# A change to a kernel

A Trainium2 kernel in raw Bass. Each change is traced through the code before it is run; then its result is given, and at the end why.

## The inputs

From the reference program:

~~~python
kernel_name = 'mk_audio_tower_d1_tok_audfeat512_r4_e2ca60'
~~~

The reference program's inputs, by name, type and shape:

~~~text
x: float32 [32, 750, 32]
L0_tok_W: float32 [128, 512]
L0_tok_b: float32 [128]
L0_attn_init_states: float32 [4, 64]
L0_attn_A: float32 [64, 64]
L0_attn_B: float32 [128, 256]
L0_attn_C: float32 [256, 128]
L0_attn_D: float32 [128, 128]
L0_ffn_gate_w: float32 [8, 128]
L0_ffn_biases: float32 [8]
L0_ffn_w1: float32 [8, 128, 256]
L0_ffn_w3: float32 [8, 128, 256]
L0_ffn_w2: float32 [8, 256, 128]
L0_ffn_sw1: float32 [128, 256]
L0_ffn_sw3: float32 [128, 256]
L0_ffn_sw2: float32 [256, 128]
~~~

## The kernel

This version passes the check below. Parts that the changes do not touch are left out, as marked.

~~~python
import math
from contextlib import ExitStack
import concourse.bass as bass
from concourse import mybir
F32 = mybir.dt.float32
BF16 = mybir.dt.bfloat16
I32 = mybir.dt.int32
U32 = mybir.dt.uint32
ALU = mybir.AluOpType
ACT = mybir.ActivationFunctionType
AX_X = mybir.AxisListType.X
P = 128
RING = 4
class Tile:
    def __init__(self, rnd, j, ring=RING):
        self.index = j if isinstance(rnd, int) else rnd * ring + j
        self.slot = j % ring
        self.turn = rnd + j // ring
        self.static = isinstance(rnd, int)
def wait_for(eng, sem, count):
    if isinstance(count, int) and count <= 0:
        return
    eng.wait_ge(sem, count)
def audio_tower_kernel(nc, x, tok_w, tok_b, init_states, a_mat, b_mat, c_mat, d_mat, gate_w, gate_b,
                       w1, w3, w2, sw1, sw3, sw2, out):
    B, T, F = x.shape
    D, PF = tok_w.shape
    HEADS, DH = init_states.shape
    E, _, HID = w1.shape
    STRIDE = PF // F // 2
    CH = STRIDE * F
    L = (T - 2 * STRIDE) // STRIDE + 1
    STEPS = P // B
    TILES = L // STEPS
    NH = CH // P
    NPAIR = HEADS * DH // P
    REGION = 1 << (TILES * P + 2 * P - 1).bit_length()
    RTILES = REGION // P
    RW = P + 4
    XR = 16
    WORD = 8
    NT = 2 * TILES + E - 1
    TOKENS = TILES * P
    PAD_RADIX = 1 << (TOKENS).bit_length()
    COLS = -(-(NT + 2) // WORD) * WORD
    EARLY = TILES * 12 // 23
    SPANS = [(n * EARLY // 4, (n + 1) * EARLY // 4) for n in range(4)] + [(EARLY, EARLY + 4), (EARLY + 4, EARLY + 8), (EARLY + 8, TILES)]
    assert D == P and B * STEPS == P and TILES * STEPS == L and CH == NH * P and NPAIR * P == HEADS * DH
    E2 = math.exp(2.0)
    EPS = 1e-5
    with ExitStack() as ctx:
        def sb(name, shape, dt=F32):
            return ctx.enter_context(nc.sbuf_tensor(name, shape, dt))
        def ps(name, shape, dt=F32):
            return ctx.enter_context(nc.psum_tensor(name, shape, dt))
        def sem(name):
            return ctx.enter_context(nc.semaphore(name))
        ident = sb("ident", [P, P])
# ... lines 59 to 61 left out
        w_raw = sb("w_raw", [P, PF])
        w_turned = sb("w_turned", [P, PF])
        wT = sb("wT", [P, 2 * NH, P])
        tok_b_bc = sb("tok_b_bc", [P, D])
        gate_b_bc = sb("gate_b_bc", [P, E])
        ad = sb("ad", [P, P])
        adT = sb("adT", [P, P])
        a2d = sb("a2d", [P, P])
        b_sb = sb("b_sb", [P, NPAIR, P])
        bT = sb("bT", [P, NPAIR, P])
        ba = sb("ba", [P, NPAIR, P])
        c_sb = sb("c_sb", [P, NPAIR, D])
        d_sb = sb("d_sb", [P, D])
        gate_raw = sb("gate_raw", [E, D])
        gateT = sb("gateT", [P, E])
        x0 = sb("x0", [P, NPAIR])
        xin = sb("xin", [P, L + 1, CH // STEPS])
        xT = sb("xT", [P, NH, (L + 1) * B])
        u = sb("u", [P, RING, D])
        uT = sb("uT", [P, RING, B + P])
        XT = sb("XT", [P, RING, NPAIR, P])
        xs = sb("xs", [P, NPAIR * P])
        xsT = sb("xsT", [P, NPAIR, P])
        send = sb("send", [P, TILES, 2, RW])
        tag_all = sb("tag_all", [P, TILES, 2], I32)
# ... lines 87 to 107 left out
        oh = sb("oh", [P, E], BF16)
        base = sb("base", [P, E])
        ranked = sb("ranked", [P, E])
        junk = sb("junk", [P, 2, E])
# ... lines 112 to 145 left out
        yin = xin[:, 0:L, :].rearrange("p (k j c) f -> p k j (c f)", k=TILES, j=2)
        rows_bank = ps("rows_bank", [P, 512])
        tok_ps = ps("tok_ps", [P, 512])
        uT_ps = ps("uT_ps", [P, 512])
        V_ps = ps("V_ps", [P, NPAIR, 256])
        xtok_ps = ps("xtok_ps", [P, 512])
        xsT_ps = ps("xsT_ps", [P, NPAIR, 256])
        y_ps = ps("y_ps", [P, 512])
        n_ps = ps("n_ps", [P, 512])
        up_ps = (tok_ps, y_ps)
        down_ps = (uT_ps, n_ps)
        rows_ps = (xtok_ps, rows_bank)
        hidT_ps = (V_ps[:, :, :].rearrange("p a b -> p (a b)"), xsT_ps[:, :, :].rearrange("p a b -> p (a b)"))
        shared_up_ps = hidT_ps
        shared_down_ps = rows_ps
        V = V_ps[:, :, 0:P]
        XSP = xsT_ps[:, :, 0:P]
        routed = nc.dram_tensor("routed", [E * REGION + P, RW], F32, kind="Internal").ap()
        results = nc.dram_tensor("results", [2 * TOKENS, D], F32, kind="Internal").ap()
        names = ("waits_passed w_loaded w_turned tok_b_loaded small_loaded late_loaded table_warm consts_made ad_zeroed "
                 "set_done set_copied set_vec "
                 "tok_done uT_done even_done odd_done xtok_done xsT_done y_done nT_done gate_done rank_done "
                 "xT_ready uT_copied even_copied odd_copied xsT_copied nT_copied std1_ready std2_ready "
                 "h_ready stats1_ready mom1_ready inv1_ready u_ready rowmax_ready rowinv_ready xs_ready "
                 "h2_ready stats2_ready mom2_ready inv2_ready xn_ready shift2_ready "
                 "biased_ready scores_read top_ready topi_ready pick_ready oh_ready "
                 "ranked_ready rank_read pickrank_ready slots_ready out_stored "
                 "ffn_loaded spare_padded pads_ready padded tables_made table_ready sig_ready prob_ready "
                 "sup_done sact_ready shid_ready sout_done sadded up_done act_ready hid_ready w_placed out_done yo_ready "
                 "xgT_done xgT_copied mid_ready fin_ready").split()
        S = type("S", (), {n: sem(n) for n in names})
        sent_back = [sem(f"sent_back{i}") for i in range(XR)]
        xg_loaded = [sem(f"xg_loaded{i}") for i in range(XR)]
        yin_loaded = {span: sem(f"yin_loaded{span[0]}") for span in SPANS}
        X_GROUPS = [(0, 5), (5, 9), (9, 13), (13, 17)] + [(n, min(n + 16, L + 1)) for n in range(17, L + 1, 16)]
        x_loaded = [sem(f"x_loaded{i}") for i in range(len(X_GROUPS))]
        scattered = [sem(f"scattered{i}") for i in range(RING)]
        by_quarter = x[:, 0:(L + 1) * STRIDE, :].rearrange("b (n g s) f -> g b n (s f)", g=STEPS, s=NH)
        CONSTS = 18
        ROW_RADIX = RTILES * E
        TOWER_LOOP = (RING, 2, 5, 2)
        block = ctx.enter_context(nc.Block())
        def run_steps(eng, step, last, loop=TOWER_LOOP, start=0):
            ring, first, end, shift = loop
            for s in range(start, first * ring + shift):
                step(0, s)
            with eng.Fori(first, end) as rnd:
                for s in range(shift, shift + ring):
                    step(rnd, s)
            for s in range(end * ring + shift, last + 1):
                step(0, s)
        def unrolled_steps(step, first, last):
            for s in range(first, last + 1):
                step(0, s)
        def wait_alone(eng, sem, count):
            wait_for(eng, sem, count)
            if not isinstance(count, int):
                eng.sem_inc(S.waits_passed, 1)
        def tile(rnd, s, lag, tiles=TILES, ring=RING):
            if isinstance(rnd, int) and not 0 <= s - lag < tiles:
                return None
            return Tile(rnd, s - lag, ring)
        def load_word(eng, w):
            return eng.value_load(expert_words[0:1, w:w + 1], min_val=0, max_val=E ** WORD - 1)
        def expert(k, in_words):
            return in_words[(k + 2) // WORD] // E ** ((k + 2) % WORD) % E
        def store_tile(eng, k):
            eng.dma_start(out.rearrange("b (k c) d -> k c b d", c=STEPS)[k], h2_all[:, k, :]).then_inc(S.out_stored, 16)
        @block.sync
        def _(sp):
            def load(group):
                n0, n1 = X_GROUPS[group]
                for g in range(STEPS):
                    sp.dma_start(xin[g * B:(g + 1) * B, n0:n1, :], by_quarter[g, :, n0:n1, :]).then_inc(x_loaded[group], 16)
            load(0)
            sp.dma_start(w_raw[:], tok_w).then_inc(S.w_loaded, 16)
            load(1)
            sp.dma_start(tok_b_bc[:], tok_b.unsqueeze(0).to_broadcast([P, D])).then_inc(S.tok_b_loaded, 16)
            load(2)
            sp.wait_ge(S.ad_zeroed, 1)
            for hp in range(2):
                sp.dma_start(ad[hp * DH:(hp + 1) * DH, hp * DH:(hp + 1) * DH], a_mat).then_inc(S.small_loaded, 16)
            sp.dma_start(b_sb[:, :, :], b_mat.rearrange("d (q m) -> d q m", q=NPAIR)).then_inc(S.small_loaded, 16)
            sp.dma_start(gate_raw[:], gate_w).then_inc(S.small_loaded, 16)
            sp.dma_start(x0[:], init_states.rearrange("h d -> (h d)").rearrange("(q p) -> p q", p=P), allow_slow_non_contiguous=True).then_inc(S.small_loaded, 16)
            load(3)
            sp.dma_start(gate_b_bc[:], gate_b.unsqueeze(0).to_broadcast([P, E])).then_inc(S.late_loaded, 16)
            sp.dma_start(c_sb[:, :, :], c_mat.rearrange("(q p) d -> p q d", p=P)).then_inc(S.late_loaded, 16)
            sp.dma_start(d_sb[:], d_mat).then_inc(S.late_loaded, 16)
            for group in range(4, len(X_GROUPS)):
                load(group)
            sp.dma_start(sw13[:, 0, :], sw1).then_inc(S.ffn_loaded, 16)
            sp.dma_start(sw13[:, 1, :], sw3).then_inc(S.ffn_loaded, 16)
            sp.dma_start(sw2_sb[:, :, :], sw2.rearrange("(q p) d -> p q d", p=P)).then_inc(S.ffn_loaded, 16)
            sp.dma_start(w_all[:, :, 0:HID], w1.rearrange("e p h -> p e h")).then_inc(S.ffn_loaded, 16)
            sp.dma_start(w_all[:, :, HID:2 * HID], w3.rearrange("e p h -> p e h")).then_inc(S.ffn_loaded, 16)
            for q in range(2):
                sp.dma_start(w_all[:, :, 2 * HID + q * D:2 * HID + (q + 1) * D], w2[:, q * P:(q + 1) * P, :].rearrange("e p d -> p e d")).then_inc(S.ffn_loaded, 16)
            sp.wait_ge(S.consts_made, CONSTS)
            sp.dma_start(routed[E * REGION - P:E * REGION, :], pad_row[:]).then_inc(S.spare_padded, 16)
            sp.wait_ge(S.pads_ready, 1)
# ... lines 247 to 270 left out
            for k0, k1 in SPANS:
                sp.dma_start(yin[:, k0:k1, :, :], by_tile[:, k0:k1, :, :]).then_inc(yin_loaded[k0, k1], 16)
            for k in range(TILES):
                sp.wait_ge(S.fin_ready, k + 1)
                store_tile(sp, k)
            sp.wait_ge(S.out_stored, 16 * TILES)
        @block.gpsimd
        def _(pool):
            pool.memset(ad[:], 0.0).then_inc(S.ad_zeroed, 1)
            pool.memset(ident[:], 0.0).then_inc(S.consts_made, 1)
            pool.memset(tri[:], 1.0).then_inc(S.consts_made, 1)
            pool.memset(ones[:], 1.0).then_inc(S.consts_made, 1)
            pool.iota(iota8[:], [[1, E]], base=0, channel_multiplier=0, allow_small_or_imprecise_dtypes=True).then_inc(S.consts_made, 1)
            pool.iota(base[:], [[REGION, E]], base=0, channel_multiplier=0, allow_small_or_imprecise_dtypes=True).then_inc(S.consts_made, 1)
            pool.memset(uT[:, 0, 0:B], 0.0).then_inc(S.consts_made, 1)
            pool.memset(XT[:, RING - 1, :, :], 0.0).then_inc(S.consts_made, 1)
            pool.iota(tag_all[:, :, :], [[2 * P, TILES], [1, 2]], base=0, channel_multiplier=2).then_inc(S.consts_made, 1)
            pool.iota(tile_no[:], [[1, COLS]], base=-2, channel_multiplier=0, allow_small_or_imprecise_dtypes=True).then_inc(S.consts_made, 1)
            pool.iota(region_at[:], [[REGION, E]], base=0, channel_multiplier=0, allow_small_or_imprecise_dtypes=True).then_inc(S.consts_made, 1)
            pool.memset(upto[:, :, :], 1.0).then_inc(S.consts_made, 1)
            pool.memset(pad_row[:], 0.0).then_inc(S.consts_made, 1)
            pool.memset(send[:, :, :, D:RW].rearrange("p t j a -> p (t j) a"), 0.0).then_inc(S.consts_made, 1)
            pool.wait_ge(S.consts_made, 13)
            pool.iota(pad_row[:, D:D + 1].bitcast(I32), [[0, 1]], base=2 * TOKENS, channel_multiplier=0).then_inc(S.consts_made, 1)
            pool.tensor_copy(send[:, :, :, D:D + 1].bitcast(I32).rearrange("p t j a -> p t (j a)"), tag_all[:, :, :]).then_inc(S.consts_made, 1)
            pool.affine_select(out=upto[:, :, :], in_=upto[:, :, :], compare_op=ALU.is_ge, fill=0.0, base=0,
                               pattern=[[1, E], [-1, E]], channel_multiplier=0).then_inc(S.consts_made, 1)
            pool.affine_select(out=ident[:], in_=ident[:], compare_op=ALU.not_equal, fill=1.0, base=0,
                               pattern=[[-1, P]], channel_multiplier=1).then_inc(S.consts_made, 1)
            pool.affine_select(out=tri[:], in_=tri[:], compare_op=ALU.is_gt, fill=0.0, base=0,
                               pattern=[[1, P]], channel_multiplier=-1).then_inc(S.consts_made, 1)
            for k in range(TILES):
                pool.wait_ge(S.xn_ready, k + 1)
                pool.wait_ge(S.slots_ready, k + 1)
                for j in range(2):
                    pool.indirect_dma_start(out=routed, out_offset=bass.IndirectOffsetOnAxis(ap=slot_all[:, k, j:j + 1], axis=0),
                                            in_=send[:, k, j, :], in_offset=None).then_inc(scattered[k % RING], 16)
            for k in range(NT):
                pool.wait_ge(S.yo_ready, k + 1)
                pool.indirect_dma_start(out=results, out_offset=bass.IndirectOffsetOnAxis(ap=xg[:, k % XR, D:D + 1].bitcast(I32), axis=0),
                                        in_=yo[:, k % XR, :], in_offset=None, bounds_check=2 * TOKENS - 1,
                                        oob_is_err=False).then_inc(sent_back[k % XR], 16)
        @block.tensor
        def _(pe):
            pe.wait_ge(S.consts_made, CONSTS)
            pe.wait_ge(S.w_turned, 2)
            for q in range(2 * NH):
                ins = pe.transpose(tok_ps[:, q * P:(q + 1) * P], w_turned[:, q * P:(q + 1) * P], ident[:])
            ins.then_inc(S.set_done, 1)
            def prepare():
                pe.wait_ge(S.small_loaded, 16 * 5)
                pe.transpose(y_ps[:, 0:P], ad[:], ident[:])
                for q in range(NPAIR):
                    pe.transpose(y_ps[:, (1 + q) * P:(2 + q) * P], b_sb[:, q, :], ident[:])
                pe.transpose(y_ps[:, 3 * P:3 * P + E], gate_raw[:], ident[0:E, 0:E]).then_inc(S.set_done, 1)
                pe.wait_ge(S.set_copied, 3)
                pe.matmul(y_ps[:, 0:P], adT[:], ad[:], start=True, stop=True)
                for q in range(NPAIR):
                    ins = pe.matmul(y_ps[:, (1 + q) * P:(2 + q) * P], bT[:, q, :], ad[:], start=True, stop=True)
                ins.then_inc(S.set_done, 1)
            def step(rnd, s):
                if t := tile(rnd, s, 5):
                    wait_for(pe, S.xs_ready, t.index + 1)
                    wait_for(pe, S.xsT_copied, t.index)
                    for q in range(NPAIR):
                        ins = pe.transpose(XSP[:, q, :], xs[:, q * P:(q + 1) * P], ident[:])
                    ins.then_inc(S.xsT_done, 1)
                if t := tile(rnd, s, 4):
                    wait_for(pe, S.odd_copied, t.index + 1)
                    wait_for(pe, S.xs_ready, t.index)
                    for q in range(NPAIR):
                        ins = pe.transpose(xtok_ps[:, q * P:(q + 1) * P], XT[:, t.slot, q, :], ident[:])
                    ins.then_inc(S.xtok_done, 1)
                if t := tile(rnd, s, 3):
                    wait_for(pe, S.uT_copied, t.index + 1)
                    wait_for(pe, S.odd_copied, t.index)
                    if t.static and t.index == 0:
                        pe.wait_ge(S.set_copied, 4)
                    for q in range(NPAIR):
                        pe.matmul(V[:, q, :], b_sb[:, q, :], uT[:, t.slot, B:B + P], start=q == 0, stop=False, skip_group_check=True)
                    for q in range(NPAIR):
                        pe.matmul(V[:, q, :], ba[:, q, :], uT[:, t.slot, 0:P], start=False, stop=False, skip_group_check=True)
                    prev = (t.slot - 1) % RING
                    if t.static and t.index == 0:
                        pe.wait_ge(S.set_vec, 1)
                        pe.matmul(V[:, :, 0:B], ad[:], XT[:, prev, :, P - B:P], start=False, stop=False, skip_group_check=True)
                    pe.matmul(V[:, :, 0:P // 2], a2d[:], XT[:, prev, :, P // 2:P], start=False, stop=False,
                              skip_group_check=True).then_inc(S.even_done, 1)
                if t := tile(rnd, s, 7):
                    wait_for(pe, S.xn_ready, t.index + 1)
                    wait_for(pe, S.scores_read, t.index)
                    pe.transpose(n_ps[:, 0:P], send[:, t.index, 0, 0:D], ident[:]).then_inc(S.nT_done, 1)
                if t := tile(rnd, s, 8):
                    wait_for(pe, S.oh_ready, t.index + 1)
                    wait_for(pe, S.uT_copied, min(t.index + 6, TILES) if t.static else t.index + 6)
                    pe.matmul(uT_ps[:, P:P + E], tri[:], oh[:], start=True, stop=True)
                    pe.matmul(uT_ps[:, P + E:P + 2 * E], ones[:], oh[:], start=True, stop=True).then_inc(S.rank_done, 1)
                if t := tile(rnd, s, 1):
                    wait_for(pe, S.xT_ready, t.index + 1)
                    wait_for(pe, S.h_ready, t.index)
                    if t.static and t.index == 0:
                        pe.wait_ge(S.set_copied, 1)
                    for q in range(2 * NH):
                        off = t.index * P + (q // NH) * B
                        ins = pe.matmul(tok_ps[:, 0:D], xT[:, q % NH, off:off + P], wT[:, q, :], start=q == 0, stop=q == 2 * NH - 1)
                    ins.then_inc(S.tok_done, 1)
                if t := tile(rnd, s, 7):
                    wait_for(pe, S.nT_copied, t.index + 1)
                    pe.matmul(n_ps[:, 2 * P:2 * P + E], nT[:], gateT[:], start=True, stop=True).then_inc(S.gate_done, 1)
                if t := tile(rnd, s, 3):
                    wait_for(pe, S.even_copied, t.index + 1)
                    pe.matmul(V[:, :, P // 2:P], a2d[:], XT[:, t.slot, :, 0:P // 2], start=False, stop=True,
                              skip_group_check=True).then_inc(S.odd_done, 1)
                if t := tile(rnd, s, 2):
                    wait_for(pe, S.u_ready, t.index + 1)
                    wait_for(pe, S.rank_read, t.index - 5)
                    pe.transpose(uT_ps[:, 0:P], u[:, t.slot, :], ident[:]).then_inc(S.uT_done, 1)
                if t := tile(rnd, s, 5):
                    wait_for(pe, S.xsT_copied, t.index + 1)
                    wait_for(pe, S.h2_ready, t.index)
                    if t.static and t.index == 0:
                        pe.wait_ge(S.late_loaded, 16 * 3)
                    for q in range(NPAIR):
                        pe.matmul(y_ps[:, 0:D], xsT[:, q, :], c_sb[:, q, :], start=q == 0, stop=False)
                    pe.matmul(y_ps[:, 0:D], uT[:, t.slot, B:B + P], d_sb[:], start=False, stop=True).then_inc(S.y_done, 1)
            step(0, 0)
            step(0, 1)
            prepare()
            unrolled_steps(step, 2, TILES + 5)
            pe.wait_ge(S.ffn_loaded, 16 * 7)
            def up(ps_bank, weights, xT_ap):
                for w in range(2):
                    for q in range(2):
                        at = (2 * w + q) * P
                        ins = pe.matmul(ps_bank[:, at:at + P], weights[:, w, q * P:(q + 1) * P], xT_ap, start=True, stop=True)
                return ins
            def shared_up(k):
                pe.wait_ge(S.shid_ready, max(k - 1, 0))
                up(shared_up_ps[k % 2], sw13, nT_all[:, k, :]).then_inc(S.sup_done, 1)
            def shared_down(k):
                pe.wait_ge(S.shid_ready, k + 1)
                pe.wait_ge(S.sadded, max(k - 1, 0))
                for q in range(2):
                    ins = pe.matmul(shared_down_ps[k % 2][:, 0:D], hid[:, k % 2, q, :], sw2_sb[:, q, :], start=q == 0, stop=q == 1)
                ins.then_inc(S.sout_done, 1)
            def shared(first, end, begun=0):
                for k in range(first, end):
                    if k >= first + begun:
                        shared_up(k)
                    if k > first:
                        shared_down(k - 1)
                shared_down(end - 1)
# ... lines 423 to 433 left out
            def transpose_rows(t):
                wait_for(pe, xg_loaded[t.slot], (t.turn + 1) * 16)
                wait_for(pe, S.xgT_copied, t.index - 1)
                pe.transpose(rows_ps[t.slot % 2][:, 0:P], xg[:, t.slot, 0:D], ident[:]).then_inc(S.xgT_done, 1)
            def step(s):
                if t := tile(0, s, 0, NT, XR):
                    wait_for(pe, S.xgT_copied, t.index + 1)
                    wait_for(pe, S.w_placed, t.index + 1)
                    wait_for(pe, S.hid_ready, t.index - 1)
                    for q in range(4):
                        ins = pe.matmul(up_ps[t.index % 2][:, q * P:(q + 1) * P], w_now[:, t.index % 3, q * P:(q + 1) * P],
                                        xgT[:, t.index % 4, :], start=True, stop=True)
                    ins.then_inc(S.up_done, 1)
                if t := tile(0, s, -2, NT, XR):
                    transpose_rows(t)
                if t := tile(0, s, 1, NT, XR):
                    wait_for(pe, S.hid_ready, t.index + 1)
                    wait_for(pe, S.yo_ready, t.index - 1)
                    for q in range(2):
                        ins = pe.matmul(down_ps[t.index % 2][:, 0:D], hid[:, t.index % 2, q, :], w_now[:, t.index % 3, 2 * HID + q * D:2 * HID + (q + 1) * D],
                                        start=q == 0, stop=q == 1)
                    ins.then_inc(S.out_done, 1)
            pe.wait_ge(S.table_ready, 2)
            transpose_rows(Tile(0, 0, XR))
            transpose_rows(Tile(0, 1, XR))
            for s in range(NT + 1):
                step(s)
            pe.wait_ge(S.xgT_copied, NT)
            shared(EARLY, TILES)
        @block.scalar
        def _(act):
            def copy(o, i, scale=1.0):
                return act.activation(o, i, ACT.Copy, scale=scale)
            act.wait_ge(S.consts_made, 4)
            act.activation(warm[:], iota8[:, 0:1], ACT.Sqrt, bias=EPS).then_inc(S.table_warm, 1)
            act.wait_ge(S.set_done, 1)
            copy(wT[:, :, :], tok_ps[:, :].rearrange("p (q d) -> p q d", q=2 * NH)).then_inc(S.set_copied, 1)
            def step(rnd, s):
                if t := tile(rnd, s, 5):
                    wait_for(act, S.xsT_done, t.index + 1)
                    copy(xsT[:, :, :], XSP, scale=E2).then_inc(S.xsT_copied, 1)
                if t := tile(rnd, s, 2):
                    wait_for(act, S.mom1_ready, t.index + 1)
                    act.activation(std1[:], mom1[:, 1:2], ACT.Sqrt, bias=EPS).then_inc(S.std1_ready, 1)
                if t := tile(rnd, s, 6):
                    wait_for(act, S.mom2_ready, t.index + 1)
                    act.activation(std2[:], mom2[:, 1:2], ACT.Sqrt, bias=EPS).then_inc(S.std2_ready, 1)
                if t := tile(rnd, s, 3):
                    wait_for(act, S.even_done, t.index + 1)
                    copy(XT[:, t.slot, :, 0:P // 2], V[:, :, 0:P // 2]).then_inc(S.even_copied, 1)
                if t := tile(rnd, s, 7):
                    wait_for(act, S.nT_done, t.index + 1)
                    copy(nT[:], n_ps[:, 0:P])
                    copy(nT_all[:, bass.ds(t.index, 1), :].rearrange("p a d -> p (a d)"), n_ps[:, 0:P]).then_inc(S.nT_copied, 1)
                if t := tile(rnd, s, 3):
                    wait_for(act, S.odd_done, t.index + 1)
                    copy(XT[:, t.slot, :, P // 2:P], V[:, :, P // 2:P]).then_inc(S.odd_copied, 1)
                if t := tile(rnd, s, 2):
                    wait_for(act, S.uT_done, t.index + 1)
                    copy(uT[:, t.slot, B:B + P], uT_ps[:, 0:P])
                    copy(uT[:, (t.slot + 1) % RING, 0:B], uT_ps[:, P - B:P]).then_inc(S.uT_copied, 1)
                if t := tile(rnd, s, 6):
                    wait_for(act, S.shift2_ready, t.index + 1)
                    h2 = h2_all[:, t.index, :].unsqueeze(1).to_broadcast([P, 2, D])
                    act.activation(send[:, t.index, :, 0:D], h2, ACT.Identity, bias=shift2[:], scale=inv2[:]).then_inc(S.xn_ready, 1)
            step(0, 0)
            step(0, 1)
            act.wait_ge(S.set_done, 2)
            copy(adT[:], y_ps[:, 0:P])
            copy(gateT[:], y_ps[:, 3 * P:3 * P + E]).then_inc(S.set_copied, 1)
            copy(bT[:, :, :], y_ps[:, P:3 * P].rearrange("p (q d) -> p q d", q=NPAIR)).then_inc(S.set_copied, 1)
            act.wait_ge(S.set_done, 3)
            copy(a2d[:], y_ps[:, 0:P])
            copy(ba[:, :, :], y_ps[:, P:3 * P].rearrange("p (q d) -> p q d", q=NPAIR)).then_inc(S.set_copied, 1)
            unrolled_steps(step, 2, TILES + 5)
            act.activation(warm[:], iota8[:, 0:1], ACT.Sigmoid)
            unrolled_steps(step, TILES + 6, TILES + 7)
            act.wait_ge(S.scores_read, TILES)
            act.activation(sig[:, :, :], top_s[:, :, 0:2], ACT.Sigmoid).then_inc(S.sig_ready, 1)
            def shared_silu(k):
                act.wait_ge(S.sup_done, k + 1)
                act.wait_ge(S.shid_ready, max(k - 1, 0))
                act.activation(act_h[:, k % 2, :], shared_up_ps[k % 2][:, 0:2 * P], ACT.Silu).then_inc(S.sact_ready, 1)
            for k in range(EARLY):
                shared_silu(k)
            def copy_rows(t):
                wait_for(act, S.xgT_done, t.index + 1)
                copy(xgT[:, t.index % 4, :], rows_ps[t.slot % 2][:, 0:P]).then_inc(S.xgT_copied, 1)
            def step(s):
                if t := tile(0, s, 0, NT, XR):
                    wait_for(act, S.up_done, t.index + 1)
                    wait_for(act, S.hid_ready, t.index - 1)
                    act.activation(act_h[:, t.index % 2, :], up_ps[t.index % 2][:, 0:2 * P], ACT.Silu).then_inc(S.act_ready, 1)
                if t := tile(0, s, -2, NT, XR):
                    copy_rows(t)
                if t := tile(0, s, 1, NT, XR):
                    wait_for(act, S.out_done, t.index + 1)
                    if t.index >= XR:
                        act.wait_ge(sent_back[t.slot], t.turn * 16)
                    copy(yo[:, t.slot, :], down_ps[t.index % 2][:, 0:D]).then_inc(S.yo_ready, 1)
            copy_rows(Tile(0, 0, XR))
            copy_rows(Tile(0, 1, XR))
# ... lines 536 to 541 left out
        def _(dve):
            dve.wait_ge(S.w_loaded, 16)
            for h in range(2):
                dve.tensor_copy(w_turned[:, h * CH:(h + 1) * CH].rearrange("d (s g f) -> d s g f", s=NH, g=STEPS),
                                w_raw[:, h * CH:(h + 1) * CH].rearrange("d (g s f) -> d s g f", s=NH, g=STEPS)).then_inc(S.w_turned, 1)
            dve.wait_ge(S.consts_made, CONSTS)
            def step(rnd, s):
                ln1, ln2, srt, cho, mx = (tile(rnd, s, lag) for lag in (2, 6, 8, 7, 4))
                if t := ln1:
                    h1 = h2_all[:, bass.ds(t.index, 1), :].rearrange("p a d -> p (a d)")
                    wait_for(dve, S.tok_done, t.index + 1)
                    dve.tensor_tensor(h1, tok_ps[:, 0:D], tok_b_bc[:], ALU.add).then_inc(S.h_ready, 1)
                if t := srt:
                    wait_alone(dve, S.topi_ready, t.index + 1)
                    pick = pick_all[:, bass.ds(t.index, 1), :, :].rearrange("p a j e -> p (a j) e")
                    dve.tensor_tensor(pick, iota8[:].unsqueeze(1).to_broadcast([P, 2, E]),
                                      top_i[:, 0:2].unsqueeze(2).to_broadcast([P, 2, E]), ALU.is_equal).then_inc(S.pick_ready, 1)
                if t := ln2:
                    h2 = h2_all[:, bass.ds(t.index, 1), :].rearrange("p a d -> p (a d)")
                    wait_for(dve, S.y_done, t.index + 1)
                    dve.tensor_tensor(h2, y_ps[:, 0:D], h2, ALU.add).then_inc(S.h2_ready, 1)
                if t := srt:
                    wait_for(dve, S.pick_ready, t.index + 1)
# ... lines 565 to 577 left out
                if t := mx:
                    wait_for(dve, S.xtok_done, t.index + 1)
                    xh = xtok_ps[:, 0:NPAIR * P].rearrange("p (h d) -> p h d", h=HEADS)
                    dve.tensor_reduce(rowmax[:], xh, AX_X, ALU.max, apply_absolute_value=True).then_inc(S.rowmax_ready, 1)
                if t := ln1:
                    wait_for(dve, S.std1_ready, t.index + 1)
# ... lines 584 to 596 left out
                if t := mx:
                    wait_for(dve, S.rowinv_ready, t.index + 1)
                    dve.tensor_tensor(xs[:].rearrange("p (h d) -> p h d", h=HEADS), xh,
                                      rowinv[:].unsqueeze(2).to_broadcast([P, HEADS, DH]), ALU.mult).then_inc(S.xs_ready, 1)
                if t := srt:
                    wait_for(dve, S.rank_done, t.index + 1)
                    wait_for(dve, S.rank_read, t.index)
                    dve.tensor_tensor(ranked[:], uT_ps[:, P:P + E], base[:], ALU.add).then_inc(S.ranked_ready, 1)
                    dve.tensor_tensor(base[:], base[:], uT_ps[:, P + E:P + 2 * E], ALU.add).then_inc(S.rank_read, 1)
                if t := cho:
                    wait_for(dve, S.gate_done, t.index + 1)
                    dve.tensor_tensor(biased[:], n_ps[:, 2 * P:2 * P + E], gate_b_bc[:], ALU.add).then_inc(S.biased_ready, 1)
                    dve.max(top_s[:, t.index, :], n_ps[:, 2 * P:2 * P + E]).then_inc(S.scores_read, 1)
                if t := srt:
                    wait_for(dve, S.ranked_ready, t.index + 1)
                    pick = pick_all[:, bass.ds(t.index, 1), :, :].rearrange("p a j e -> p (a j) e")
                    dve.tensor_tensor(junk[:, :, :], pick, ranked[:].unsqueeze(1).to_broadcast([P, 2, E]), ALU.mult).then_inc(S.pickrank_ready, 1)
                if t := cho:
                    wait_alone(dve, S.biased_ready, t.index + 1)
# ... lines 616 to 623 left out
                if t := tile(rnd, s, -1):
                    n0, n1 = (0 if t.index == 0 else 4 * t.index + 1), 4 * t.index + 5
                    group = [n1 <= end for _, end in X_GROUPS].index(True)
                    dve.wait_ge(x_loaded[group], 16 * STEPS)
                    dve.transpose(xT[:, :, n0 * B:n1 * B].rearrange("p q (n b) -> p n q b", b=B),
                                  xin[:, n0:n1, :].rearrange("p n (q f) -> p n q f", q=NH)).then_inc(S.xT_ready, 1)
            step(0, -1)
            dve.wait_ge(S.tok_b_loaded, 16)
            step(0, 0)
            step(0, 1)
            step(0, 2)
            dve.wait_ge(S.small_loaded, 16 * 5)
            for q in range(NPAIR):
                ins = dve.tensor_copy(XT[:, RING - 1, q, P - B:P], x0[:, q:q + 1].to_broadcast([P, B]))
            ins.then_inc(S.set_vec, 1)
            dve.wait_ge(S.late_loaded, 16 * 3)
            unrolled_steps(step, 3, TILES + 8)
            def gate_hidden(turn, banks, done):
                dve.tensor_tensor(hid[:, turn, :, :].rearrange("p q n -> p (q n)"), act_h[:, turn, :],
                                  banks[turn][:, 2 * P:4 * P], ALU.mult).then_inc(done, 1)
            def shared_gate(k):
                dve.wait_ge(S.sact_ready, k + 1)
                dve.wait_ge(S.sout_done, max(k - 1, 0))
                gate_hidden(k % 2, shared_up_ps, S.shid_ready)
            def shared_add(k):
                dve.wait_ge(S.sout_done, k + 1)
                dve.tensor_tensor(h2_all[:, k, :], shared_down_ps[k % 2][:, 0:D], h2_all[:, k, :], ALU.add).then_inc(S.sadded, 1)
            def early(k):
                shared_gate(k)
                if k > 0:
                    shared_add(k - 1)
            made = 0
            def link(ins):
                nonlocal made
                made += 1
                ins.then_inc(S.tables_made, 1)
                dve.wait_ge(S.tables_made, made)
            def over(ap, n):
                return ap.unsqueeze(1).to_broadcast([1, n, E])
            def pack(o, i, radix, first=0):
                pairs = i[:, first:first + 2 * o.shape[1]].rearrange("a (n two) -> a n two", two=2)
                return dve.scalar_tensor_tensor(out=o[:], in0=pairs[:, :, 1], scalar=float(radix), in1=pairs[:, :, 0], op0=ALU.mult, op1=ALU.add)
            dve.wait_ge(S.rank_read, TILES)
            link(dve.tensor_tensor(cnt_f[:], base[0:1, :], region_at[0:1, :], ALU.subtract))
            pack(pad_words, cnt_f, PAD_RADIX).then_inc(S.pads_ready, 1)
            early(0)
# ... lines 670 to 674 left out
            early(1)
            link(dve.tensor_tensor(past[:, :, :], tile_no[:].unsqueeze(2).to_broadcast([1, COLS, E]), over(ends[:], COLS), ALU.is_ge))
            link(dve.tensor_reduce(t_exp[:], past[:, :, :], AX_X, ALU.add))
            early(2)
# ... lines 679 to 695 left out
            link(dve.reciprocal(sig_inv[:], sig_sum[:]))
            dve.tensor_tensor(prob[:, :, :], sig[:, :, :], sig_inv[:].unsqueeze(2).to_broadcast([P, TILES, 2]), ALU.mult).then_inc(S.prob_ready, 1)
            dve.wait_ge(S.table_ready, 2)
            words = []
# ... lines 700 to 704 left out
            def place_weights(k):
                wait_for(dve, S.out_done, k - 2)
                dve.tensor_copy(w_now[:, k % 3, :], w_all[:, bass.ds(expert(k, words), 1), :].rearrange("p a h -> p (a h)")).then_inc(S.w_placed, 1)
# ... lines 708 to 718 left out
            def combine(k0, k1):
                dve.wait_ge(S.sadded, k1)
                for k in range(k0, k1):
                    dve.scalar_tensor_tensor(out=h2_all[:, k, :], in0=yin[:, k, 0, :], scalar=prob[:, k, 0:1], in1=h2_all[:, k, :],
                                             op0=ALU.mult, op1=ALU.add).then_inc(S.mid_ready, 1)
                for k in range(k0, k1):
                    dve.wait_ge(S.mid_ready, k + 1)
                    dve.scalar_tensor_tensor(out=h2_all[:, k, :], in0=yin[:, k, 1, :], scalar=prob[:, k, 1:2], in1=h2_all[:, k, :],
                                             op0=ALU.mult, op1=ALU.add).then_inc(S.fin_ready, 1)
# ... lines 728 to 741 left out
_INS = ["x", "L0_tok_W", "L0_tok_b", "L0_attn_init_states", "L0_attn_A", "L0_attn_B", "L0_attn_C", "L0_attn_D",
        "L0_ffn_gate_w", "L0_ffn_biases", "L0_ffn_w1", "L0_ffn_w3", "L0_ffn_w2", "L0_ffn_sw1", "L0_ffn_sw3", "L0_ffn_sw2"]
_OUT = ((32, 92, 128), "float32")
def kernel(**inputs):
# ... lines 746 to 751 left out
    for name in _INS:
        a = _np.ascontiguousarray(inputs[name])
        arrays[f"in_{name}_dram"] = a
        args.append(nc.dram_tensor(f"in_{name}_dram", a.shape, _mybir.dt.from_np(a.dtype), kind="ExternalInput").ap())
    shape, dtype = _OUT
    args.append(nc.dram_tensor("out_dram", shape, _mybir.dt.from_np(_np.dtype(dtype)), kind="ExternalOutput").ap())
# ... lines 758 to 761 left out
~~~

## The check

Each version is built for the chip and then run in the instruction-level simulator with its race detector on. The run must end, and the outputs must be finite and agree with the reference within bounds. A version can fail by a data race, a semaphore race, a deadlock, NaN or inf, wrong values, a read of memory that it has not written, or a refusal by the build. The simulator fills memory that was never written with NaN and refuses most reads of bytes that still belong to an earlier tile.

## Change 1, to the kernel above

~~~diff
--- before.py
+++ after.py
@@ -162,7 +162,7 @@
         XSP = xsT_ps[:, :, 0:P]
         routed = nc.dram_tensor("routed", [E * REGION + P, RW], F32, kind="Internal").ap()
         results = nc.dram_tensor("results", [2 * TOKENS, D], F32, kind="Internal").ap()
-        names = ("waits_passed w_loaded w_turned tok_b_loaded small_loaded late_loaded table_warm consts_made ad_zeroed "
+        names = ("waits_passed w_loaded w_turned tok_b_loaded small_loaded late_loaded table_warm consts_made ad_zeroed ident_zeroed ident_made x0_loaded gate_loaded "
                  "set_done set_copied set_vec "
                  "tok_done uT_done even_done odd_done xtok_done xsT_done y_done nT_done gate_done rank_done "
                  "xT_ready uT_copied even_copied odd_copied xsT_copied nT_copied std1_ready std2_ready "
@@ -181,7 +181,7 @@
         x_loaded = [sem(f"x_loaded{i}") for i in range(len(X_GROUPS))]
         scattered = [sem(f"scattered{i}") for i in range(RING)]
         by_quarter = x[:, 0:(L + 1) * STRIDE, :].rearrange("b (n g s) f -> g b n (s f)", g=STEPS, s=NH)
-        CONSTS = 18
+        CONSTS = 16
         ROW_RADIX = RTILES * E
         TOWER_LOOP = (RING, 2, 5, 2)
         block = ctx.enter_context(nc.Block())
@@ -218,18 +218,11 @@
                 for g in range(STEPS):
                     sp.dma_start(xin[g * B:(g + 1) * B, n0:n1, :], by_quarter[g, :, n0:n1, :]).then_inc(x_loaded[group], 16)
             load(0)
-            sp.dma_start(w_raw[:], tok_w).then_inc(S.w_loaded, 16)
+            sp.dma_start(tok_b_bc[:], tok_b.unsqueeze(0).to_broadcast([P, D])).then_inc(S.tok_b_loaded, 16)
             load(1)
-            sp.dma_start(tok_b_bc[:], tok_b.unsqueeze(0).to_broadcast([P, D])).then_inc(S.tok_b_loaded, 16)
+            sp.dma_start(x0[:], init_states.rearrange("h d -> (h d)").rearrange("(q p) -> p q", p=P), allow_slow_non_contiguous=True).then_inc(S.x0_loaded, 16)
             load(2)
-            sp.wait_ge(S.ad_zeroed, 1)
-            for hp in range(2):
-                sp.dma_start(ad[hp * DH:(hp + 1) * DH, hp * DH:(hp + 1) * DH], a_mat).then_inc(S.small_loaded, 16)
-            sp.dma_start(b_sb[:, :, :], b_mat.rearrange("d (q m) -> d q m", q=NPAIR)).then_inc(S.small_loaded, 16)
-            sp.dma_start(gate_raw[:], gate_w).then_inc(S.small_loaded, 16)
-            sp.dma_start(x0[:], init_states.rearrange("h d -> (h d)").rearrange("(q p) -> p q", p=P), allow_slow_non_contiguous=True).then_inc(S.small_loaded, 16)
             load(3)
-            sp.dma_start(gate_b_bc[:], gate_b.unsqueeze(0).to_broadcast([P, E])).then_inc(S.late_loaded, 16)
             sp.dma_start(c_sb[:, :, :], c_mat.rearrange("(q p) d -> p q d", p=P)).then_inc(S.late_loaded, 16)
             sp.dma_start(d_sb[:], d_mat).then_inc(S.late_loaded, 16)
             for group in range(4, len(X_GROUPS)):
@@ -277,7 +270,10 @@
         @block.gpsimd
         def _(pool):
             pool.memset(ad[:], 0.0).then_inc(S.ad_zeroed, 1)
-            pool.memset(ident[:], 0.0).then_inc(S.consts_made, 1)
+            pool.memset(ident[:], 0.0).then_inc(S.ident_zeroed, 1)
+            pool.wait_ge(S.ident_zeroed, 1)
+            pool.affine_select(out=ident[:], in_=ident[:], compare_op=ALU.not_equal, fill=1.0, base=0,
+                               pattern=[[-1, P]], channel_multiplier=1).then_inc(S.ident_made, 1)
             pool.memset(tri[:], 1.0).then_inc(S.consts_made, 1)
             pool.memset(ones[:], 1.0).then_inc(S.consts_made, 1)
             pool.iota(iota8[:], [[1, E]], base=0, channel_multiplier=0, allow_small_or_imprecise_dtypes=True).then_inc(S.consts_made, 1)
@@ -290,13 +286,11 @@
             pool.memset(upto[:, :, :], 1.0).then_inc(S.consts_made, 1)
             pool.memset(pad_row[:], 0.0).then_inc(S.consts_made, 1)
             pool.memset(send[:, :, :, D:RW].rearrange("p t j a -> p (t j) a"), 0.0).then_inc(S.consts_made, 1)
-            pool.wait_ge(S.consts_made, 13)
+            pool.wait_ge(S.consts_made, 12)
             pool.iota(pad_row[:, D:D + 1].bitcast(I32), [[0, 1]], base=2 * TOKENS, channel_multiplier=0).then_inc(S.consts_made, 1)
             pool.tensor_copy(send[:, :, :, D:D + 1].bitcast(I32).rearrange("p t j a -> p t (j a)"), tag_all[:, :, :]).then_inc(S.consts_made, 1)
             pool.affine_select(out=upto[:, :, :], in_=upto[:, :, :], compare_op=ALU.is_ge, fill=0.0, base=0,
                                pattern=[[1, E], [-1, E]], channel_multiplier=0).then_inc(S.consts_made, 1)
-            pool.affine_select(out=ident[:], in_=ident[:], compare_op=ALU.not_equal, fill=1.0, base=0,
-                               pattern=[[-1, P]], channel_multiplier=1).then_inc(S.consts_made, 1)
             pool.affine_select(out=tri[:], in_=tri[:], compare_op=ALU.is_gt, fill=0.0, base=0,
                                pattern=[[1, P]], channel_multiplier=-1).then_inc(S.consts_made, 1)
             for k in range(TILES):
@@ -312,22 +306,26 @@
                                         oob_is_err=False).then_inc(sent_back[k % XR], 16)
         @block.tensor
         def _(pe):
-            pe.wait_ge(S.consts_made, CONSTS)
+            pe.wait_ge(S.ident_made, 1)
             pe.wait_ge(S.w_turned, 2)
             for q in range(2 * NH):
                 ins = pe.transpose(tok_ps[:, q * P:(q + 1) * P], w_turned[:, q * P:(q + 1) * P], ident[:])
             ins.then_inc(S.set_done, 1)
-            def prepare():
-                pe.wait_ge(S.small_loaded, 16 * 5)
+            def turn_small():
+                pe.wait_ge(S.small_loaded, 16 * 3)
                 pe.transpose(y_ps[:, 0:P], ad[:], ident[:])
                 for q in range(NPAIR):
-                    pe.transpose(y_ps[:, (1 + q) * P:(2 + q) * P], b_sb[:, q, :], ident[:])
-                pe.transpose(y_ps[:, 3 * P:3 * P + E], gate_raw[:], ident[0:E, 0:E]).then_inc(S.set_done, 1)
+                    ins = pe.transpose(y_ps[:, (1 + q) * P:(2 + q) * P], b_sb[:, q, :], ident[:])
+                ins.then_inc(S.set_done, 1)
+            def square():
                 pe.wait_ge(S.set_copied, 3)
                 pe.matmul(y_ps[:, 0:P], adT[:], ad[:], start=True, stop=True)
                 for q in range(NPAIR):
                     ins = pe.matmul(y_ps[:, (1 + q) * P:(2 + q) * P], bT[:, q, :], ad[:], start=True, stop=True)
                 ins.then_inc(S.set_done, 1)
+            def turn_gate():
+                pe.wait_ge(S.gate_loaded, 16 * 2)
+                pe.transpose(y_ps[:, 3 * P:3 * P + E], gate_raw[:], ident[0:E, 0:E]).then_inc(S.set_done, 1)
             def step(rnd, s):
                 if t := tile(rnd, s, 5):
                     wait_for(pe, S.xs_ready, t.index + 1)
@@ -376,6 +374,8 @@
                     ins.then_inc(S.tok_done, 1)
                 if t := tile(rnd, s, 7):
                     wait_for(pe, S.nT_copied, t.index + 1)
+                    if t.index == 0:
+                        pe.wait_ge(S.set_copied, 5)
                     pe.matmul(n_ps[:, 2 * P:2 * P + E], nT[:], gateT[:], start=True, stop=True).then_inc(S.gate_done, 1)
                 if t := tile(rnd, s, 3):
                     wait_for(pe, S.even_copied, t.index + 1)
@@ -389,13 +389,16 @@
                     wait_for(pe, S.xsT_copied, t.index + 1)
                     wait_for(pe, S.h2_ready, t.index)
                     if t.static and t.index == 0:
-                        pe.wait_ge(S.late_loaded, 16 * 3)
+                        pe.wait_ge(S.late_loaded, 16 * 2)
                     for q in range(NPAIR):
                         pe.matmul(y_ps[:, 0:D], xsT[:, q, :], c_sb[:, q, :], start=q == 0, stop=False)
                     pe.matmul(y_ps[:, 0:D], uT[:, t.slot, B:B + P], d_sb[:], start=False, stop=True).then_inc(S.y_done, 1)
+            turn_small()
             step(0, 0)
             step(0, 1)
-            prepare()
+            square()
+            turn_gate()
+            pe.wait_ge(S.consts_made, CONSTS)
             unrolled_steps(step, 2, TILES + 5)
             pe.wait_ge(S.ffn_loaded, 16 * 7)
             def up(ps_bank, weights, xT_ap):
@@ -464,10 +467,17 @@
         def _(act):
             def copy(o, i, scale=1.0):
                 return act.activation(o, i, ACT.Copy, scale=scale)
-            act.wait_ge(S.consts_made, 4)
+            act.dma_start(w_raw[:], tok_w).then_inc(S.w_loaded, 16)
+            act.wait_ge(S.ad_zeroed, 1)
+            for hp in range(2):
+                act.dma_start(ad[hp * DH:(hp + 1) * DH, hp * DH:(hp + 1) * DH], a_mat).then_inc(S.small_loaded, 16)
+            act.dma_start(b_sb[:, :, :], b_mat.rearrange("d (q m) -> d q m", q=NPAIR)).then_inc(S.small_loaded, 16)
+            act.wait_ge(S.consts_made, 3)
             act.activation(warm[:], iota8[:, 0:1], ACT.Sqrt, bias=EPS).then_inc(S.table_warm, 1)
             act.wait_ge(S.set_done, 1)
             copy(wT[:, :, :], tok_ps[:, :].rearrange("p (q d) -> p q d", q=2 * NH)).then_inc(S.set_copied, 1)
+            act.dma_start(gate_raw[:], gate_w).then_inc(S.gate_loaded, 16)
+            act.dma_start(gate_b_bc[:], gate_b.unsqueeze(0).to_broadcast([P, E])).then_inc(S.gate_loaded, 16)
             def step(rnd, s):
                 if t := tile(rnd, s, 5):
                     wait_for(act, S.xsT_done, t.index + 1)
@@ -499,12 +509,13 @@
             step(0, 0)
             step(0, 1)
             act.wait_ge(S.set_done, 2)
-            copy(adT[:], y_ps[:, 0:P])
-            copy(gateT[:], y_ps[:, 3 * P:3 * P + E]).then_inc(S.set_copied, 1)
+            copy(adT[:], y_ps[:, 0:P]).then_inc(S.set_copied, 1)
             copy(bT[:, :, :], y_ps[:, P:3 * P].rearrange("p (q d) -> p q d", q=NPAIR)).then_inc(S.set_copied, 1)
             act.wait_ge(S.set_done, 3)
             copy(a2d[:], y_ps[:, 0:P])
             copy(ba[:, :, :], y_ps[:, P:3 * P].rearrange("p (q d) -> p q d", q=NPAIR)).then_inc(S.set_copied, 1)
+            act.wait_ge(S.set_done, 4)
+            copy(gateT[:], y_ps[:, 3 * P:3 * P + E]).then_inc(S.set_copied, 1)
             unrolled_steps(step, 2, TILES + 5)
             act.activation(warm[:], iota8[:, 0:1], ACT.Sigmoid)
             unrolled_steps(step, TILES + 6, TILES + 7)
@@ -632,11 +643,11 @@
             step(0, 0)
             step(0, 1)
             step(0, 2)
-            dve.wait_ge(S.small_loaded, 16 * 5)
+            dve.wait_ge(S.x0_loaded, 16)
             for q in range(NPAIR):
                 ins = dve.tensor_copy(XT[:, RING - 1, q, P - B:P], x0[:, q:q + 1].to_broadcast([P, B]))
             ins.then_inc(S.set_vec, 1)
-            dve.wait_ge(S.late_loaded, 16 * 3)
+            dve.wait_ge(S.gate_loaded, 16 * 2)
             unrolled_steps(step, 3, TILES + 8)
             def gate_hidden(turn, banks, done):
                 dve.tensor_tensor(hid[:, turn, :, :].rearrange("p q n -> p (q n)"), act_h[:, turn, :],
~~~

### Trace

1. The diff in order.
 - `names` gains four semaphores.
 - `CONSTS` goes 18 to 16.
 - SP loses `w_raw`, `ad`, `b_sb`, `gate_raw`, `gate_b_bc`; `x0` moves to `x0_loaded`.
 - Pool makes `ident` early under `ident_zeroed`/`ident_made`, and its inner wait goes 13 to 12.
 - PE waits on `ident_made`; `prepare` splits into `turn_small`, `square`, `turn_gate`, all on the `y_ps` bank.
 - PE's gate matmul gains `set_copied` 5; `late_loaded` goes to 32.
 - ACT issues the `w_raw`, `ad`, `b_sb`, `gate_raw` and `gate_b_bc` DMAs, and copies `gateT` last, after `set_done` 4.
 - DVE waits on `x0_loaded` 16 and `gate_loaded` 32.

2. Semaphore space. The names string held 78 entries and now holds 82. L is 92, so X_GROUPS has 4 + 5 = 9 entries. The total is 82 + 16 + 16 + 7 + 9 + 4 = 134, below the 256 in the Trainium skill's overview.

3. Pool counts. Increments on `consts_made` before the inner wait: tri, ones, iota8, base, uT, XT, tag_all, tile_no, region_at, upto, pad_row, send = 12. After it: pad_row iota, send copy, upto select, tri select = 4. The sum is 16, which is `CONSTS`. The ident select reads what the memset wrote, and `pool.wait_ge(S.ident_zeroed, 1)` sits between them. ACT's `wait_ge(S.consts_made, 3)` covers tri, ones, iota8, so `iota8` is written before the warm activation. This closes.

4. DMA counts. `small_loaded`: two `ad` blocks and `b_sb`, 48, matching `16 * 3`. `late_loaded`: `c_sb`, `d_sb`, 32. `gate_loaded`: `gate_raw`, `gate_b_bc`, 32. `x0_loaded`: 16. Each consumer waits for the full total, so no partial completion can satisfy a wait. Plain same-dtype DMAs from ACT are legal HWDGE. The `ad` blocks follow `act.wait_ge(S.ad_zeroed, 1)`, so the memset is complete first.

5. Can constants be used early, now that PE starts on `ident_made` alone? Before `pe.wait_ge(S.consts_made, CONSTS)` PE reads only `ident`, `w_turned`, `ad`, `b_sb`, `xT`, `wT`, `adT`, `bT`, `gate_raw`. `tri`, `ones`, `uT[:, 0, 0:B]` and the zeroed `XT` slot 3 are read from step 2 on, after that wait. ACT writes `uT` only after `uT_done`, which follows it. DVE waits for `CONSTS` before its steps and before writing `XT` from `x0`. These close.

6. Deadlock. PE: set_done 1, `turn_small` gives set_done 2, step(0,0) has no tile, and step(0,1) does tile 0 with `set_copied` 1, `xT_ready` 1 and `h_ready` 0. DVE's step(0,-1) supplies `xT_ready` without needing PE. ACT copies `wT` (set_copied 1), has no tile in steps 0 and 1, then copies `adT` (2) and `bT` (3). `square` passes and makes set_done 3; ACT makes set_copied 4. `turn_gate` makes set_done 4; ACT makes set_copied 5. The gate matmul of tile 0, at s=7, waits for 5. No cycle appears.

7. `turn_small` against `square` on `y_ps`. The bank is [P, 512] fp32, 2048 bytes, exactly one bank. ACT reads 0:P and P:3P after set_done 2; PE rewrites after `pe.wait_ge(S.set_copied, 3)`, and the third increment is on the `bT` copy, the second of the two reads in ACT's strict FIFO. This pair is ordered.

8. `square` against `turn_gate` on `y_ps`. After set_done 3 ACT runs `copy(a2d[:], y_ps[:, 0:P])` and `copy(ba[:, :, :], y_ps[:, P:3 * P]...)`, reaching set_copied 4. PE, right after `square()`, runs `turn_gate`: `pe.wait_ge(S.gate_loaded, 16 * 2)` and then `pe.transpose(y_ps[:, 3 * P:3 * P + E], ...)`. Does any wait put that write behind ACT's two reads? `gate_loaded` is raised by DMAs that ACT issued after the `wT` copy, long before set_done 3; it says nothing about the later copies. The last `set_copied` value PE waited for is 3. The 4 is awaited only at tile 0 of lag 3, after `turn_gate`.

9. Could the order run the other way, with the reads after the transpose? ACT waits for set_done 3, raised by the last matmul of `square`; the transpose increments to 4, and ACT awaits 4 only after both copies. So write and reads are unordered in both directions. The byte ranges are disjoint (columns 384 up against 0 to 383), but all lie in one bank, and both accesses touch partitions in all the quadrants that the output covers: the gate transpose has D = 128 output partitions and ACT reads 128. The PSUM page of the Trainium skill states that a TensorE write and a ScalarE read on one bank × quadrant at once raise `PSUM_COLLISION`, disjoint columns included, and give wrong read data. The old `prepare` had the gate transpose before set_done 2, ahead of every ACT read of that bank.

10. Timing makes it likely in practice too: the gate load is issued early, so PE normally proceeds straight from the `square` matmuls to the transpose just as ACT starts on `a2d`.

11. The `y` matmul into `y_ps` at lag 5 follows `xsT_copied`, which ACT raises after all setup copies, so it is ordered. `tok_ps`: step(0,1) follows `set_copied` 1. The `gateT` copy waits for set_done 4, with its bytes written. DVE's gate bias read follows `gate_loaded` 32. The left-out kernel lines do not bear on the pair of step 8.

12. Forecast: counts, liveness and data values line up; the one fault is the unordered PE transpose into the `y_ps` bank while ACT reads `a2d` and `ba` from it. It is a PSUM bank conflict between two engines with no semaphore between them, and should be reported as a race during setup, before any output is produced. The remaining doubt is whether the detector works by bank rather than by byte.

Verdict before the run: it fails with a data race (chance of passing: 10 in 100).

### Result

The version failed with a data race.

~~~text
PsumBankConflict: PSUM bank conflict (core 0): Activation READ(y_ps) and the earlier PE WRITE(y_ps) both use PSUM bank 6, partitions 0-31, and nothing orders them: the earlier instruction is PE instruction #15 and engine Activation is only synchronized with PE instructions through #14.
Prior Instruction I-1524 :  PE Matmult wait:S[gate_loaded]>=32 out=[dt.float32@y_ps_set+384:[[512, 128], [1, 8]]] in=[dt.float32@ident_set:[[128, 8], [1, 8]], dt.float32@gate_raw_set:[[128, 8], [1, 128]]] start_tensor_calc=True stop_tensor_calc=True is_transpose=True tile_size=(32, 128) tile_position=(0, 0)  update:S[set_done]++1
Current Instruction I-3405 : ACT Activation wait:S[set_done]>=3 out=[dt.float32@a2d_set:[[128, 128], [1, 128]]] in=[dt.float32@y_ps_set:[[512, 128], [1, 128]], 0, 1, 0] func=ActivationFunctionType.Copy 
~~~

## Trying a fix

Steps 8 and 9 found this fault: PE instruction #15, the `gate_raw` transpose at `y_ps` +384, waits only for `gate_loaded` 32, while the Activation read into `a2d`, after `set_done` 3, is synchronized through #14. Both use bank 6; the transpose needs `set_copied` 4.

~~~diff
--- before.py
+++ after.py
@@ -326,4 +326,5 @@
             def turn_gate():
                 pe.wait_ge(S.gate_loaded, 16 * 2)
+                pe.wait_ge(S.set_copied, 4)
                 pe.transpose(y_ps[:, 3 * P:3 * P + E], gate_raw[:], ident[0:E, 0:E]).then_inc(S.set_done, 1)
             def step(rnd, s):
~~~

The fourth `set_copied` increment sits on the `ba` copy, behind the `a2d` copy in ACT's queue, so both reads end before the transpose writes. ACT reaches it after `set_done` 3 without needing `turn_gate`, so no cycle arises, and no count changes. The `gateT` copy still follows `set_done` 4. The remaining risk is a second fault that the early stop hid, perhaps in a left-out line; the printed counts all close. Chance of passing: 90 in 100.

The patched version passed the check.

The run confirms that a wait for `set_copied` 4 in front of the gate transpose cures the bank conflict, and that the check finds no second fault behind it; the patched version was not run on a chip. The wait gives up the overlap of that transpose with ACT's `a2d` and `ba` copies. An output in `n_ps`, whose printed uses start at lag 7, might keep the overlap; no run tested that.

## Why change 1 failed

The deciding rule, in the message and on the Trainium skill's PSUM page, is that two engines on one bank × quadrant need an order, whichever bytes they touch. On a chip, the page's measurements say, the copies could read wrong data whenever the two overlap (not run).

The trace in hindsight. The forecast was right, by the true cause. Step 8 decided it, and step 9 excluded the opposite order and applied the bank × quadrant rule; both hold.

Recounted: 78 + 4 names and 134 semaphores in all, 12 + 4 = 16 for `CONSTS`, and DMA totals of 48, 32, 32 and 16. Step 10's timing, and "long before" in step 8, are guesses that the finding does not need. The result settles the closing doubt: the checker reports by bank, since the columns were disjoint. The patched version passed with those counts unchanged.

To carry over. When a setup step is split or moved later in a shared PSUM bank, check that each of its accesses is ordered, before or after, with every access by another engine to the same bank and quadrant, even at disjoint columns. A wait on the operand's DMA does not by itself give that order.
